# Two transformer layers with attention and top-2-of-8 expert feed-forward

A Trainium2 kernel in raw Bass, and a series of changes to it. Each change is traced through the code, then its result is given.

The kernel runs eight batches of 256 tokens through two layers; each layer does attention, picks two of eight experts per token, scatters rows to `dispatch` buffers, runs 40 expert tiles and combines the results. The sync queue loads tiles and context, TensorE multiplies and transposes into the eight banks of `ps`, ScalarE evacuates banks and takes exponentials, VectorE does maxima, reciprocals and low-half subtractions, and gpsimd does normalising products, weight splitting and indirect DMAs. Each engine has its own program, written as Python functions that emit some batches straight-line with integer indices and others inside a `Fori` loop with a register index. Order between engines comes only from semaphores: names in `once` count over the whole kernel, and names in `twice` have a per-layer total that `after` adds as the offset for layer 1.

## The inputs

The reference program's inputs, by name, type and shape:

~~~text
x: float32 [8, 256, 128]
ctx_1024: float32 [8, 256, 128]
mask_Bx16xS2_ik1: int32 [8, 16, 256]
L0_xattn_Wq: float32 [128, 128]
L0_xattn_bq: float32 [128]
L0_xattn_Wk: float32 [128, 128]
L0_xattn_bk: float32 [128]
L0_xattn_Wv: float32 [128, 128]
L0_xattn_bv: float32 [128]
L0_ffn_W_router: float32 [128, 8]
L0_ffn_b_router: float32 [8]
L0_ffn_W1: float32 [8, 128, 512]
L0_ffn_b1: float32 [8, 512]
L0_ffn_W2: float32 [8, 512, 128]
L0_ffn_b2: float32 [8, 128]
L1_xattn_w_q: float32 [1024, 128]
L1_xattn_w_k: float32 [1024, 128]
L1_xattn_w_v: float32 [1024, 128]
L1_xattn_w_o: float32 [128, 1024]
L1_ffn_W_gate: float32 [128, 8]
L1_ffn_Wg: float32 [8, 128, 352]
L1_ffn_Wu: float32 [8, 128, 352]
L1_ffn_Wd: float32 [8, 352, 128]
~~~

## The kernel

This version passes the check below. Parts that the changes do not touch are left out, as marked.

~~~python
from contextlib import ExitStack
import numpy as np
import concourse.bass as bass
import concourse.mybir as mybir
from concourse.alu_op_type import AluOpType as ALU
F32, F32R, BF16 = mybir.dt.float32, mybir.dt.float32r, mybir.dt.bfloat16
I32, U32 = mybir.dt.int32, mybir.dt.uint32
ACT = mybir.ActivationFunctionType
AX = mybir.AxisListType.X
P = 128
B, S, D, H = 8, 256, 128, 16
QT = S // P
T = B * S
TT = T // P
DK0 = D // H
DK1 = 64
HB = 4
G = H // HB
M1 = H // 2
E, TOPK = 8, 2
F0, F1 = 512, 352
C0 = F0 // P
C1 = -(-F1 // P)
FP1 = C1 * P
NTILE = 40
REGION = T + P
ROWS = E * REGION + P
PAY = D + 1
NOWHERE = 5000
EPS = 1e-5
# ... lines 31 to 41 left out
CF = _n
# ... lines 43 to 47 left out
CB = _n
def constants():
# ... lines 50 to 55 left out
    f[:, slice(*_c["choice"])] = np.tile(np.arange(E), TOPK)
# ... lines 57 to 65 left out
    b[:, slice(*_b["causal"])] = np.tile(np.where(p[None, :] > p[:, None], -MASKED1, 0), (1, 2))
# ... lines 67 to 73 left out
def program(nc, a, out):
    xs = [nc.dram_tensor(f"dispatch{n}", (ROWS, PAY), F32, kind="Internal").ap() for n in range(2)]
    yc = [nc.dram_tensor(f"results{n}", (TOPK * T, D), F32, kind="Internal").ap() for n in range(2)]
    with ExitStack() as ctx:
        def sb(name, shape, dt=F32):
            return ctx.enter_context(nc.sbuf_tensor(name, shape, dt))
        ps = ctx.enter_context(nc.psum_tensor("ps", [P, 8, 512], F32))
# ... lines 81 to 144 left out
        def cst(name):
            return cf[:, slice(*_c[name])]
        def cstb(name):
            return cb[:, slice(*_b[name])]
# ... lines 149 to 170 left out
        ot1 = work[:, 15360:17408].rearrange("p (m n) -> p m n", m=M1)
        xt = work[:, 0:4 * PAY].rearrange("p (r n) -> p r n", r=4)
        he = work[:, 1024:2048].rearrange("p (r n) -> p r n", r=2)
        ht = work[:, 2048:3072].rearrange("p (r n) -> p r n", r=2)
        hb = work[:, 3072:4096].rearrange("p (r n) -> p r n", r=2)
        ye = work[:, 4096:4096 + 4 * D].rearrange("p (r n) -> p r n", r=4)
        sg = work[:, 5120:5120 + 2 * F1].rearrange("p (r n) -> p r n", r=2)
        yfin = work[:, 8192:12288].rearrange("p (c t d) -> p c t d", c=TOPK, t=TT)
        once = """consts_in bias_in xa_in xb_in wv_in wr_in wo_in b1_in b2_in mask_in
            st_in0 st_in1 wqk_in wqk_hi he_pad wqk_split wup_split st_split w2_in wd_in
            cb_ready mask_ready v0_clear v0_ready bias_ready blank_set blank_ready slots_blank0 slots_blank1
            qk_chi v_evac a_psum a_max mt_psum qm_ready b_psum b_exp ot_psum o_rec o_mul base_set mx_clear
            s_psum s_max s_nb s_exp s_rec s_norm pt_psum pt_evac v1_evac op_psum wl_hi wl_split fin_in0 fin_in1 fin_in2 fin_in3 fin_one fin_sum out_done
            passed_sp passed_ve passed_po""".split()
        twice = dict(ctx_in0=64, ctx_in1=64, ctx_hi=B, ctx_split=B, ln_stats0=4 * B, ln_stats1=4 * B, rs_chain0=14 * B, rs_chain1=14 * B, rs_ready0=B, rs_ready1=B, xn_ready=B, xt_psum=B, x_hi=B, x_split=B,
                     qk_psum=4 * B, qk_ready=4 * B, v_psum=B, pv_psum=4 * B, pv_evac=2 * B, x_add=2 * B,
                     pay_ready=B, pay_dest=2 * B, pay_copy=B, t2_psum=B, t2_evac=B, lg_psum=B, lg_done=B, top_done=5 * B,
                     hot_done=B, hotb_done=B, diff_done=B, exp_done=B, wts_den=B, wts_one=B, wts_done=B, pfx_psum=B,
                     pos_done=B, slot_chain=3 * B, slot_ready=B, sent0=256, sent1=256, table=19, table_ready=1, ends_ready=1,
                     e_x=NTILE, e_xhi=NTILE, e_xlo=NTILE, e_h=NTILE, e_hs=0, e_hcopy=NTILE, e_ht=NTILE,
                     e_htev=NTILE, e_y=NTILE, e_yev=NTILE, e_dst=NTILE, comb_one=B, comb=B, y_in0=128, y_in1=128)
        for k in range(4):
            twice.update({f"xe_in{k}": 4 * NTILE, f"es_out{k}": 4 * NTILE})
        s = {n: ctx.enter_context(nc.semaphore(n)) for n in [*once, *twice]}
        def after(l, name, count):
            return s[name], count + l * twice[name]
        block = ctx.enter_context(nc.Block())
        def settle(eng):
            eng.sem_inc(s[{nc.sync: "passed_sp", nc.vector: "passed_ve"}.get(eng, "passed_po")], 1)
        def no(b):
            return 2 * b[0] + b[1]
        def par(b):
            return b[1] % 2
        def half(b):
            return b[0] + b[1] // 2
        def off(b, d):
            return (b[0], b[1] + d)
        def tno(t):
            return 4 * t[0] + t[1]
        def tq(t):
            return t[0] + t[1] // 4
        def pipeline(eng, prologue, body, epilogue):
            prologue()
            body((0, 0), True, False)
            with eng.Fori(0, 3) as i:
                body((i, 1), True, True)
                body((i, 2), True, True)
            body((0, 7), False, True)
            epilogue((0, 7))
        def ahead(b, d):
            return not isinstance(b[0], int) or 0 <= no(b) + d < B
        def need(eng, sem, count):
            if not (isinstance(count, int) and count <= 0):
                eng.wait_ge(sem, count)
        def batches(eng, body):
            body((0, -1))
            body((0, 0))
            with eng.Fori(0, 2) as i:
                body((i, 1))
                body((i, 2))
            for k in (5, 6, 7, 8):
                body((0, k))
        def steps(eng, step, begin=lambda i: None):
            table = begin(0)
            for k in range(4):
# ... lines 236 to 241 left out
            for k in range(3):
                step((0, NTILE + k), NTILE + k, table)
        def experts_of(eng, l, i):
            return eng.value_load(tile_e[0:1, l, bass.ds(i, 1)], min_val=0, max_val=8 ** 6 - 1)
        def expert(table, t, d):
            return (table >> (3 * (t[1] % 4 - d + 3))) & 7
# ... lines 248 to 250 left out
        def _(sp):
# ... lines 252 to 269 left out
            def context(l, c):
                sp.wait_ge(*after(l, "v_psum", (no(c) - 1) * (4 if l else 1)))
                settle(sp)
                sp.wait_ge(*after(l, "ctx_split", no(c) - 1))
                settle(sp)
                sp.dma_start(ct[:, par(c), :], a["ctxT"][:, bass.ds(no(c) * S, S)]).then_inc(s[f"ctx_in{par(c)}"], 16)
# ... lines 276 to 297 left out
            def results(l, c):
                for ch in range(TOPK):
                    src = yc[l][bass.ds(ch * T + no(c) * S, S), :].rearrange("(t p) d -> p t d", p=P)
                    sp.dma_start(ybuf[:, par(c), ch, :, :], src).then_inc(s[f"y_in{par(c)}"], 16)
            def all_out(l):
                for k in range(4):
                    sp.wait_ge(*after(l, f"es_out{k}", 16 * (NTILE // 4)))
            tiles(0)
            all_out(0)
            for k in range(2):
                results(0, (0, k))
                sp.dma_start(ct[:, k, :], a["ctxT"][:, k * S:(k + 1) * S]).then_inc(s[f"ctx_in{k}"], 16)
            sp.dma_start(w_dn[:, 0:E * C1 * D], a["wd"]).then_inc(s["wd_in"], 16)
            with sp.Fori(0, 3) as i:
                for k in (2, 3):
                    sp.wait_ge(*after(0, "comb", no((i, k)) - 1))
                    settle(sp)
                    results(0, (i, k))
                    context(1, (i, k))
            tiles(1)
            all_out(1)
            for q in range(4):
                for ch in range(TOPK):
                    src = yc[1][ch * T + q * T // 4:ch * T + (q + 1) * T // 4, :].rearrange("(t p) d -> p t d", p=P)
                    sp.dma_start(yfin[:, ch, q * TT // 4:(q + 1) * TT // 4, :], src).then_inc(s[f"fin_in{q}"], 16)
        @block.tensor
        def _(pe):
            m = ps[:, 7, :]
            def transpose_x(l, c, free):
                if free:
                    pe.wait_ge(*free)
                pe.wait_ge(*after(l, "xn_ready", no(c) + 1))
# ... lines 330 to 470 left out
                        prefix(0, d, None)
            transpose_x(0, (0, 0), None)
            pe.wait_ge(s["cb_ready"], 16)
            pe.wait_ge(s["wqk_split"], 1)
            pe.wait_ge(s["mask_ready"], 1)
            pe.wait_ge(s["wv_in"], 32)
            pe.wait_ge(s["wr_in"], 48)
            project0((0, 0), 0)
            project0((0, 0), 1)
            batches(pe, body0)
            def experts(l):
                pe.wait_ge(*after(l, "table_ready", 1))
                pe.wait_ge(s["wup_split"], E if l == 0 else 3 * E)
                pe.wait_ge(s["wd_in" if l else "w2_in"], 16)
                pe.wait_ge(*after(l, "pos_done", B))
                if l == 1:
                    pe.wait_ge(s["he_pad"], 1)
                cc, ff = (C1, F1) if l else (C0, F0)
                def step(t, known, table):
                    e_up = expert(table, t, 1) if live(known, 1) else None
                    e_dn = expert(table, t, 3) if live(known, 3) else None
                    if live(known, 0):
                        pe.wait_ge(*after(l, f"xe_in{t[1] % 4}", 16 * (tq(t) + 1)))
                        if known:
                            pe.wait_ge(*after(l, "e_xlo", tno(t)))
                        pe.transpose(ps[:, 0, 0:P], xt[:, t[1] % 4, 0:D], ident).then_inc(s["e_x"], 1)
                    if live(known, 1):
                        u = off(t, -1)
                        pe.wait_ge(*after(l, "e_xlo", tno(u) + 1))
                        if known > 2:
                            pe.wait_ge(*after(l, "e_hcopy", tno(u) - 1))
                        for half_ in range(2 if l else 1):
                            bk = 1 + 2 * par(u) + half_ if l else 1 + par(u)
                            for n, (i, j) in enumerate(((0, 0), (1, 0), (0, 1))):
                                w = w_up[:, bass.ds(e_up * (ff * (4 if l else 2)) + (2 * half_ + j) * ff, ff)]
                                mm = pe.matmul(ps[:, bk, 0:ff], ex[:, par(u), i, :], w, start=(n == 0), stop=(n == 2))
                        mm.then_inc(s["e_h"], 1)
                    if live(known, 2):
                        u = off(t, -2)
                        pe.wait_ge(*after(l, "e_hcopy", tno(u) + 1))
                        if known > 3:
                            pe.wait_ge(*after(l, "e_htev", tno(u) - 1))
                        for k in range(cc):
                            tr = pe.transpose(ps[:, 5 + par(u), k * P:(k + 1) * P], he[:, par(u), k * P:(k + 1) * P], ident)
                        tr.then_inc(s["e_ht"], 1)
                    if live(known, 3):
                        u = off(t, -3)
                        pe.wait_ge(*after(l, "e_htev", tno(u) + 1))
                        if known > 3:
                            pe.wait_ge(*after(l, "e_yev", tno(u)))
                        for k in range(cc):
                            mm = pe.matmul(ps[:, 7, 0:D], ht[:, par(u), k * P:(k + 1) * P],
                                           w_dn[:, bass.ds(e_dn * (cc * D) + k * D, D)], start=(k == 0), stop=(k == cc - 1))
                        mm.then_inc(s["e_y"], 1)
                steps(pe, step, lambda i: experts_of(pe, l, i))
# ... lines 526 to 548 left out
            def scores1(b, pp, first):
                if pp == 0:
                    pe.wait_ge(*after(1, "qk_ready", 8 * no(b) + 8))
                if not (first and pp < 2):
                    pe.wait_ge(s["s_exp"], 8 * no(b) + pp - 1)
                for e in range(2):
                    bk = ps[:, 2 * (pp % 2) + e, :]
# ... lines 556 to 560 left out
                    mm = pe.matmul(bk[:, 0:3 * P].rearrange("p (c n) -> p c n", c=3)[:, 0:3:2, :], cstb("ident"),
                                   cstb("causal").rearrange("p (c n) -> p c n", c=2), start=False, stop=True,
                                   skip_group_check=True)
                mm.then_inc(s["s_psum"], 1)
            def turn1(b, pp, first):
                n = 8 * no(b) + pp
                pe.wait_ge(s["s_norm"], n + 1)
                if not (first and pp == 0):
                    pe.wait_ge(s["pt_evac"], n)
                for e in range(2):
                    for k in range(3):
                        tr = pe.transpose(ps[:, 4 + e, k * P:(k + 1) * P], p1[:, pp % 2, e, k * P:(k + 1) * P], ident)
                tr.then_inc(s["pt_psum"], 1)
            def mix1(b, pp, first):
                n = 8 * no(b) + pp
                pe.wait_ge(s["pt_evac"], n + 1)
                if pp == 0:
                    pe.wait_ge(s["v1_evac"], 4 * no(b) + 4)
                if pp % 2 == 0 and not (first and pp == 0):
                    pe.wait_ge(*after(1, "pv_evac", 4 * no(b) + pp // 2))
# ... lines 581 to 589 left out
            def output1(b, free):
                pe.wait_ge(*free)
                pe.wait_ge(*after(1, "pv_evac", 4 * no(b) + 4))
                for t in range(QT):
                    for k in range(M1):
                        mm = pe.matmul(m[:, t * P:(t + 1) * P], ot1[:, k, t * P:(t + 1) * P], wo1[:, k, :],
                                       start=(k == 0), stop=(k == M1 - 1))
                mm.then_inc(s["op_psum"], 1)
            pe.wait_ge(s["wl_split"], 3)
            pe.wait_ge(s["wo_in"], 16)
# ... lines 600 to 657 left out
            def epilogue1(b):
                mix1(b, 5, False)
                for pp in (6, 7):
                    turn1(b, pp, False)
                    mix1(b, pp, False)
                output1(b, after(1, "pos_done", no(b)))
                transpose_t2(1, b, None)
                logits(1, b, None)
                prefix(1, b, None)
# ... lines 667 to 669 left out
        def _(act):
            act.dma_start(stage[:, 0, :], a["wqk"]).then_inc(s["wqk_in"], 16)
            act.dma_start(bias0[:, :, :], a["bias0"]).then_inc(s["bias_in"], 16)
            act.dma_start(maskraw, a["mask"]).then_inc(s["mask_in"], 16)
            m = ps[:, 7, :]
            def x_high(l, c):
                act.wait_ge(*after(l, "xt_psum", no(c) + 1))
                act.activation(hl[:, par(c), 0, 0, :], m[:, 0:S], ACT.Copy).then_inc(s["x_hi"], 1)
            def low_base(c, u):
                w, gp = 1 - u % 2, u // 2
# ... lines 680 to 691 left out
            def take_out0(b, hf):
                act.wait_ge(*after(0, "pv_psum", 4 * no(b) + 2 * hf + 2))
                act.activation(ot0[:, par(b), 2 * hf:2 * hf + 2, :], ps[:, 6, :].rearrange("p (g n) -> p g n", g=2),
                               ACT.Copy).then_inc(s["pv_evac"], 1)
            def t2_out(l, b):
                act.wait_ge(*after(l, "t2_psum", no(b) + 1))
                act.activation(xnt[:, :], m[:, 0:S], ACT.Copy).then_inc(s["t2_evac"], 1)
            def weight_exp(l, b):
                act.wait_ge(*after(l, "diff_done", no(b) + 1))
                act.activation(edl[:, :], dlt[:, :], ACT.Exp).then_inc(s["exp_done"], 1)
            act.wait_ge(s["wqk_in"], 16)
            act.activation(wqk[:, :, 0, :], stage[:, 0, :].rearrange("p (w n) -> p w n", w=2), ACT.Copy).then_inc(s["wqk_hi"], 1)
            act.wait_ge(s["mask_in"], 16)
            act.activation(maskb[:, :, :], maskraw, ACT.Copy).then_inc(s["mask_ready"], 1)
            act.wait_ge(s["consts_in"], 16)
            act.wait_ge(s["bias_ready"], 2)
# ... lines 708 to 730 left out
            def experts(l):
                def step(t, known, table):
                    if live(known, 0):
                        act.wait_ge(*after(l, "e_x", tno(t) + 1))
                        if known > 1:
                            act.wait_ge(*after(l, "e_h", tno(t) - 1))
                        act.activation(ex[:, par(t), 0, :], ps[:, 0, 0:P], ACT.Copy).then_inc(s["e_xhi"], 1)
                    if live(known, 1):
                        u = off(t, -1)
                        act.wait_ge(*after(l, "e_h", tno(u) + 1))
                        if l == 0:
                            if known > 2:
                                act.wait_ge(*after(l, "e_ht", tno(u) - 1))
                            act.activation(he[:, par(u), :], ps[:, 1 + par(u), :], ACT.Copy).then_inc(s["e_hcopy"], 1)
                        else:
                            if known > 2:
                                act.wait_ge(*after(l, "e_hcopy", tno(u) - 1))
                            act.activation(sg[:, par(u), :], ps[:, 1 + 2 * par(u), 0:F1], ACT.Silu).then_inc(s["e_hs"], 1)
                steps(act, step)
            for w in range(3):
                act.wait_ge(s[f"st_in{w % 2}"], 16 * (E // 2 + 1 + w // 2))
                act.activation(w1p[:, w, 0, :], stage[:, w % 2, :], ACT.Copy).then_inc(s["wl_hi"], 1)
            experts(0)
            def qk_out(c, u, bank=7):
                act.wait_ge(*after(1, "qk_psum", 8 * no(c) + u + 1))
                dst = (kt1 if u // 4 else qt1)[:, par(c), 2 * (u % 4):2 * (u % 4) + 2, :]
                act.activation(dst, ps[:, bank, :].rearrange("p (k n) -> p k n", k=2), ACT.Copy).then_inc(s["qk_ready"], 1)
            def v_out(c, n, bank=7):
                t, hf = divmod(n, 2)
                act.wait_ge(*after(1, "v_psum", 4 * no(c) + n + 1))
                act.activation(v1[:, par(c), t, hf * 512:(hf + 1) * 512], ps[:, bank, :], ACT.Copy).then_inc(s["v1_evac"], 1)
            def exps1(b, pp, first):
                n = 8 * no(b) + pp
                act.wait_ge(s["s_nb"], n + 1)
                if not (first and pp < 2):
                    act.wait_ge(s["pt_psum"], n - 1)
                    act.wait_ge(s["s_rec"], n - 1)
                for e in range(2):
                    bk = ps[:, 2 * (pp % 2) + e, :]
                    for t, cols in ((0, slice(0, P)), (1, slice(P, 3 * P))):
                        ac = act.activation(p1[:, pp % 2, e, cols], bk[:, cols], ACT.Exp, scale=SC1,
                                            bias=nb1[:, pp % 2, e, t:t + 1], accum_out=rs1[:, pp % 2, e, t:t + 1])
                ac.then_inc(s["s_exp"], 1)
            def take_out1(b, k, first=False):
                act.wait_ge(*after(1, "pv_psum", 8 * no(b) + 2 * k + 2))
                if k == 0 and not first:
                    act.wait_ge(s["op_psum"], no(b))
                act.activation(ot1[:, 2 * k:2 * k + 2, :], ps[:, 6, :].rearrange("p (k n) -> p k n", k=2),
                               ACT.Copy).then_inc(s["pv_evac"], 1)
            def prologue1():
                c = (0, 0)
# ... lines 782 to 785 left out
                    v_out(c, n, 4 + n)
            def body1(b, ahead, behind):
                first = no(b) == 0 if isinstance(b[0], int) else False
                c, d = off(b, 1), off(b, -1)
                for p in range(M1):
                    if ahead:
                        if p == 0:
                            x_high(1, c)
                        elif p in (1, 2, 3, 4):
                            qk_out(c, {1: 1, 2: 3, 3: 5, 4: 6}[p])
                        elif p in (5, 6):
                            v_out(c, 2 * p - 10)
                    exps1(b, p, first)
                    if p in (0, 2) and behind:
                        take_out1(d, 2 + p // 2)
                    if p in (4, 6):
                        take_out1(b, p // 2 - 2, first)
                    if ahead and p in (0, 1, 2, 4):
                        qk_out(c, {0: 0, 1: 2, 2: 4, 4: 7}[p])
                    if p == 6 and behind:
                        t2_out(1, d)
                    if ahead and p in (5, 7):
                        v_out(c, p // 2 * 2 - 3)
                    if p == 7 and behind:
                        weight_exp(1, d)
            def epilogue1(b):
                take_out1(b, 2)
                take_out1(b, 3)
                t2_out(1, b)
                weight_exp(1, b)
            pipeline(act, prologue1, body1, epilogue1)
            experts(1)
            for q in range(4):
                act.wait_ge(s["fin_sum"], q + 1)
                dst = out[q * T // 4:(q + 1) * T // 4, :].rearrange("(t p) d -> p t d", p=P)
                act.dma_start(dst, x_sb[:, q * TT // 4:(q + 1) * TT // 4, :]).then_inc(s["out_done"], 16)
            act.wait_ge(s["out_done"], 64)
        @block.vector
        def _(ve):
# ... lines 825 to 843 left out
            def norm_in(l, c, used=True):
                if used:
                    ve.wait_ge(*after(l, "xt_psum", no(c) - 1))
                normalise(l, c, 0, lambda t: xn[:, par(c), t, :], "xn_ready")
# ... lines 848 to 851 left out
            def x_low(l, c):
                ve.wait_ge(*after(l, "x_hi", no(c) + 1))
                ve.tensor_tensor(hl[:, par(c), 0, 1, :], m[:, 0:S], hl[:, par(c), 0, 0, :], ALU.subtract).then_inc(s["x_split"], 1)
            def qk0(c, u):
                w, gp = 1 - u % 2, u // 2
# ... lines 857 to 892 left out
            def choose(l, b, parts=range(6)):
# ... lines 894 to 906 left out
                if 2 in parts:
                    ve.wait_ge(*after(l, "top_done", 5 * n + 2))
                    settle(ve)
                    for t in range(QT):
                        ve.max_index(topi[:, t, :], top[:, t, :], lg[:, t, :]).then_inc(s["top_done"], 1)
                    ve.tensor_tensor(dlt[:, :], top[:, :, 1], top[:, :, 0], ALU.subtract).then_inc(s["diff_done"], 1)
                if 3 in parts:
                    ve.wait_ge(*after(l, "top_done", 5 * n + 4))
# ... lines 915 to 924 left out
            def weigh(l, b, parts=range(3)):
                n = no(b)
                w = wts[:, l, bass.ds(QT * n, QT), :]
                if 0 in parts:
                    ve.wait_ge(*after(l, "exp_done", n + 1))
                    ve.tensor_scalar(den[:, :], edl[:, :], 1.0, None, ALU.add).then_inc(s["wts_den"], 1)
                if 1 in parts:
                    ve.wait_ge(*after(l, "wts_den", n + 1))
                    ve.reciprocal(w[:, :, 0], den[:, :]).then_inc(s["wts_one"], 1)
                if 2 in parts:
                    ve.wait_ge(*after(l, "wts_one", n + 1))
                    ve.tensor_tensor(w[:, :, 1], edl[:, :], w[:, :, 0], ALU.mult).then_inc(s["wts_done"], 1)
# ... lines 937 to 1083 left out
            def experts(l):
                if l == 0:
                    ve.wait_ge(s["b1_in"], 16)
                    ve.wait_ge(s["b2_in"], 16)
                else:
                    ve.memset(he[:, :, F1:FP1], 0.0).then_inc(s["he_pad"], 1)
                def step(t, known, table):
                    e2 = expert(table, t, 2) if l == 0 and live(known, 2) else None
                    e3 = expert(table, t, 3) if l == 0 and live(known, 3) else None
                    if live(known, 0):
                        ve.wait_ge(*after(l, "e_xhi", tno(t) + 1))
                        ve.tensor_tensor(ex[:, par(t), 1, :], ps[:, 0, 0:P], ex[:, par(t), 0, :], ALU.subtract).then_inc(s["e_xlo"], 1)
                    if l == 1 and live(known, 1):
                        u = off(t, -1)
                        ve.wait_ge(*after(l, "e_hs", tno(u) + 1))
                        if known > 2:
                            ve.wait_ge(*after(l, "e_ht", tno(u) - 1))
                        ve.tensor_tensor(he[:, par(u), 0:F1], sg[:, par(u), :], ps[:, 2 + 2 * par(u), 0:F1], ALU.mult).then_inc(s["e_hcopy"], 1)
                    if live(known, 2):
                        u = off(t, -2)
                        ve.wait_ge(*after(l, "e_ht", tno(u) + 1))
                        if known > 3:
                            ve.wait_ge(*after(l, "e_y", tno(u) - 1))
                        if l == 0:
                            for k in range(C0):
                                b1 = b1t[:, bass.ds(e2, 1), k]
                                op = ve.tensor_scalar(ht[:, par(u), k * P:(k + 1) * P], ps[:, 5 + par(u), k * P:(k + 1) * P],
                                                      b1, 0.0, ALU.add, ALU.max)
                            op.then_inc(s["e_htev"], 1)
                        else:
                            ve.tensor_copy(ht[:, par(u), 0:FP1], ps[:, 5 + par(u), 0:FP1]).then_inc(s["e_htev"], 1)
                    if live(known, 3):
                        u = off(t, -3)
                        ve.wait_ge(*after(l, "e_y", tno(u) + 1))
                        if not (known < 4 or (isinstance(u[0], int) and tno(u) < 4)):
                            ve.wait_ge(*after(l, f"es_out{u[1] % 4}", 16 * tq(u)))
                        if l == 0:
                            ve.tensor_tensor(ye[:, u[1] % 4, :], ps[:, 7, 0:D], b2_bc[:, bass.ds(e3 * D, D)], ALU.add).then_inc(s["e_yev"], 1)
                        else:
                            ve.tensor_copy(ye[:, u[1] % 4, :], ps[:, 7, 0:D]).then_inc(s["e_yev"], 1)
                steps(ve, step, (lambda i: None) if l else (lambda i: experts_of(ve, l, i)))
            for w in range(3):
                ve.wait_ge(s["wl_hi"], w + 1)
                ve.tensor_tensor(w1p[:, w, 1, :], stage[:, w % 2, :], w1p[:, w, 0, :], ALU.subtract).then_inc(s["wl_split"], 1)
            experts(0)
            def combine(l, c):
# ... lines 1130 to 1140 left out
            def enter1(c):
                combine(0, c)
                stats(1, c, 0)
            def row_max1(b, pp, first):
                n = 8 * no(b) + pp
                r = pp % 2
                ve.wait_ge(s["s_psum"], n + 1)
                ve.tensor_reduce(mx1[:, r, :, :], ps[:, 2 * r:2 * r + 2, 0:3 * P].rearrange("p h (c n) -> p h c n", c=3),
                                 AX, ALU.max).then_inc(s["s_max"], 1)
                ve.wait_ge(s["s_max"], 2 * n + 1)
                ve.tensor_tensor(mx1[:, r, :, 1], mx1[:, r, :, 1], mx1[:, r, :, 2], ALU.max).then_inc(s["s_max"], 1)
                ve.wait_ge(s["s_max"], 2 * n + 2)
                if not (first and pp < 2):
                    ve.wait_ge(s["s_exp"], n - 1)
                ve.tensor_scalar(nb1[:, r, :, :], mx1[:, r, :, 0:2], -SC1, None, ALU.mult).then_inc(s["s_nb"], 1)
            def recip1(b, pp, first):
                n = 8 * no(b) + pp
                r = pp % 2
                ve.wait_ge(s["s_exp"], n + 1)
                if not (first and pp < 2):
                    ve.wait_ge(s["s_norm"], n - 1)
                ve.reciprocal(rc1[:, r, :, :], rs1[:, r, :, :]).then_inc(s["s_rec"], 1)
            def pt_out(b, pp, first):
                n = 8 * no(b) + pp
                ve.wait_ge(s["pt_psum"], n + 1)
                if not (first and pp < 2):
                    ve.wait_ge(*after(1, "pv_psum", n - 1))
                ve.tensor_copy(pt1[:, pp % 2, :, :], ps[:, 4:6, 0:3 * P]).then_inc(s["pt_evac"], 1)
            def attend1(b):
                ve.wait_ge(s["op_psum"], no(b) + 1)
                for t in range(QT):
                    ve.tensor_tensor(tokens(b, t), tokens(b, t), m[:, t * P:(t + 1) * P], ALU.add).then_inc(s["x_add"], 1)
                ve.wait_ge(*after(1, "x_add", 2 * no(b) + 2))
            def body1(b, ahead, behind, more=True):
                first = no(b) == 0 if isinstance(b[0], int) else False
                c, d = off(b, 1), off(b, -1)
                for p in range(M1):
                    if p == 4 and behind:
                        attend1(d)
                    if p == 6 and behind:
                        norm_out(1, d, not (isinstance(d[0], int) and no(d) < 2))
                    if p == 0 and ahead:
                        x_low(1, c)
                    if p == 7 and behind:
                        choose(1, d, (0,))
                    row_max1(b, p, first)
                    if p >= 1:
                        recip1(b, p - 1, first)
                    elif behind:
                        recip1(d, 7, False)
                    if p == 4 and behind:
                        stats(1, d, 1)
                    if p == 7 and behind:
                        choose(1, d, range(1, 6))
                    if p >= 2:
                        pt_out(b, p - 2, first)
                    elif behind:
                        pt_out(d, 6 + p, False)
                    if p == 1 and more:
                        enter1(off(b, 2))
                    if p == 4 and more:
                        norm_in(1, off(b, 2))
                    if p == 7 and behind:
                        place(1, d)
                        weigh(1, d)
            def epilogue1(b):
                recip1(b, 7, False)
                pt_out(b, 6, False)
                pt_out(b, 7, False)
                attend1(b)
                stats(1, b, 1)
                norm_out(1, b, True)
                choose(1, b)
                place(1, b)
                table(1)
                weigh(1, b)
# ... lines 1217 to 1230 left out
            for q in range(4):
                ve.wait_ge(s[f"fin_in{q}"], 16 * TOPK)
                for ch in range(TOPK):
# ... lines 1234 to 1236 left out
                    if ch == 0:
                        op.then_inc(s["fin_one"], 1)
                        ve.wait_ge(s["fin_one"], q + 1)
                op.then_inc(s["fin_sum"], 1)
        @block.gpsimd
        def _(po):
# ... lines 1243 to 1247 left out
            def context_split(l, c):
                po.wait_ge(*after(l, f"ctx_in{par(c)}", 16 * (half(c) + 1)))
                settle(po)
                po.tensor_copy(hl[:, par(c), 1, 0, :], ct[:, par(c), :]).then_inc(s["ctx_hi"], 1)
                po.wait_ge(*after(l, "ctx_hi", no(c) + 1))
                po.tensor_tensor(hl[:, par(c), 1, 1, :], ct[:, par(c), :], hl[:, par(c), 1, 0, :], ALU.subtract).then_inc(s["ctx_split"], 1)
            def inverse_root(l, c, z):
                n0, ch = 14 * no(c), f"rs_chain{z}"
                k = 0
                v, vh, y, t = var[:, z, :], varh[:, z, :], rstd[:, z, :], rsq[:, z, :]
                def link(op):
                    nonlocal k
                    k += 1
                    op.then_inc(s[ch], 1)
                    po.wait_ge(*after(l, ch, n0 + k))
                    settle(po)
                po.wait_ge(*after(l, f"ln_stats{z}", 4 * no(c) + 4))
                settle(po)
                link(po.tensor_scalar(v, mv[:, z, :, 1], EPS, None, ALU.add))
                link(po.tensor_scalar(vh, v, -0.5, None, ALU.mult))
                link(po.tensor_scalar(y.bitcast(I32), v.bitcast(I32), -0.5, float(0x5F3759DF), ALU.mult, ALU.add))
                for n in range(3):
                    link(po.tensor_tensor(t, y, y, ALU.mult))
                    link(po.tensor_tensor(t, t, vh, ALU.mult))
                    link(po.tensor_scalar(t, t, 1.5, None, ALU.add))
                    op = po.tensor_tensor(y, t, y, ALU.mult)
                    if n < 2:
                        link(op)
                op.then_inc(s[f"rs_ready{z}"], 1)
# ... lines 1277 to 1282 left out
            had = [0, 0]
            def load(q, src, n):
                po.dma_start(stage[:, q % 2, 0:n], src(q)).then_inc(s[f"st_in{q % 2}"], 16)
                had[q % 2] += 1
            def split_piece(src, n, q, more):
                if more:
                    load(q + 1, src, n)
                po.wait_ge(s[f"st_in{q % 2}"], 16 * had[q % 2])
                hi, lo, st = w_up[:, 2 * q * n:(2 * q + 1) * n], w_up[:, (2 * q + 1) * n:(2 * q + 2) * n], stage[:, q % 2, 0:n]
                po.tensor_copy(hi, st).then_inc(s["st_split"], 1)
                split[0] += 1
                po.wait_ge(s["st_split"], split[0])
                po.tensor_tensor(lo, st, hi, ALU.subtract).then_inc(s["wup_split"], 1)
                po.wait_ge(s["wup_split"], split[0])
            split = [0]
            def piece0(q):
                return a["w1"][:, q * F0:(q + 1) * F0]
            def piece1(q):
                return a["wgu"][:, q * F1:(q + 1) * F1]
            def send(l, b):
                po.wait_ge(*after(l, "pay_ready", no(b) + 1))
                settle(po)
                for t in range(QT):
                    po.tensor_copy(pay[:, par(b), t, :, D].bitcast(U32),
                                   dest[:, bass.ds(QT * no(b) + t, 1), :].rearrange("p a c -> p (a c)")).then_inc(s["pay_dest"], 1)
                po.tensor_copy(pay[:, par(b), :, 1, 0:D], pay[:, par(b), :, 0, 0:D]).then_inc(s["pay_copy"], 1)
                po.wait_ge(*after(l, "pay_dest", 2 * no(b) + 2))
                po.wait_ge(*after(l, "pay_copy", no(b) + 1))
                po.wait_ge(*after(l, "slot_ready", no(b) + 1))
                settle(po)
                for t in range(QT):
                    for ch in range(TOPK):
                        po.indirect_dma_start(xs[l], bass.IndirectOffsetOnAxis(ap=sloti[:, par(b), t, ch:ch + 1], axis=0),
                                              pay[:, par(b), t, ch, :], None, bounds_check=ROWS - 1,
                                              oob_is_err=False).then_inc(s[f"sent{par(b)}"], 16)
            def sends(l, body):
                po.wait_ge(s[f"slots_blank{l}"], 16)
                body((0, 0), True, False)
                with po.Fori(0, 2) as i:
                    for k in (1, 2):
                        body((i, k), True, True)
                for b in (5, 6, 7):
                    body((0, b), b < 6, True)
            def body0(b):
                if ahead(b, 2):
                    need(po, *after(0, "qk_psum", 4 * no(b) + 4))
                    settle(po)
                    context_split(0, off(b, 2))
                if ahead(b, -1):
                    inverse_root(0, off(b, -1), 1)
                if ahead(b, 3):
                    inverse_root(0, off(b, 3), 0)
                if ahead(b, -1):
                    send(0, off(b, -1))
                if isinstance(b[0], int) and no(b) in (0, 5):
                    q0 = E // 2 * (no(b) // 5)
                    load(q0, piece0, F0)
                    for q in range(q0, q0 + E // 2):
                        split_piece(piece0, F0, q, q + 1 < q0 + E // 2)
                if isinstance(b[0], int) and no(b) == 6:
                    for w in range(2):
                        po.dma_start(stage[:, w, :], a["w1p"][:, w * 1024:(w + 1) * 1024]).then_inc(s[f"st_in{w}"], 16)
                        had[w] += 1
            po.wait_ge(s["slots_blank0"], 16)
            batches(po, body0)
            po.wait_ge(s["wl_split"], 1)
            po.dma_start(stage[:, 0, :], a["w1p"][:, 2048:3072]).then_inc(s["st_in0"], 16)
            had[0] += 1
            def experts(l):
                def scatter(u):
                    po.wait_ge(*after(l, "e_dst", tno(u) + 1))
                    po.wait_ge(*after(l, "e_yev", tno(u) + 1))
                    settle(po)
                    k = u[1] % 4
                    po.indirect_dma_start(yc[l], bass.IndirectOffsetOnAxis(ap=dsti[:, k:k + 1], axis=0), ye[:, k, :], None,
                                          bounds_check=TOPK * T - 1, oob_is_err=False).then_inc(s[f"es_out{k}"], 16)
                def step(t, known, table):
                    if live(known, 3):
                        scatter(off(t, -3))
                    if live(known, 0):
                        k = t[1] % 4
                        po.wait_ge(*after(l, f"xe_in{k}", 16 * (tq(t) + 1)))
                        if not (known < 4):
                            po.wait_ge(*after(l, f"es_out{k}", 16 * tq(t)))
                            settle(po)
                        po.tensor_copy(dsti[:, k:k + 1], xt[:, k, D:PAY].bitcast(U32)).then_inc(s["e_dst"], 1)
                steps(po, step)
            experts(0)
            context_split(1, (0, 0))
            def norm1(b, pp):
                n = 8 * no(b) + pp
                r = pp % 2
                po.wait_ge(s["s_rec"], n + 1)
                po.tensor_tensor(p1[:, r, :, 0:P], p1[:, r, :, 0:P], rc1[:, r, :, 0:1].broadcast_to([P, 2, P]), ALU.mult)
                po.tensor_tensor(p1[:, r, :, P:3 * P], p1[:, r, :, P:3 * P], rc1[:, r, :, 1:2].broadcast_to([P, 2, 2 * P]),
                                 ALU.mult).then_inc(s["s_norm"], 1)
            def body1(b, more, behind):
                q0 = {0: 0, 5: 4, 6: 8, 7: 12}.get(no(b)) if isinstance(b[0], int) else None
                if q0 is not None:
                    load(q0, piece1, F1)
                for pp in range(M1):
                    norm1(b, pp)
                    if pp == 2 and more:
                        inverse_root(1, off(b, 2), 0)
                    if pp == 3 and behind:
                        inverse_root(1, off(b, -1), 1)
                    if pp == 4 and more:
                        po.wait_ge(*after(1, "v_psum", 4 * no(b) + 4))
                        settle(po)
                        context_split(1, off(b, 2))
                    if q0 is not None and pp < 4:
                        split_piece(piece1, F1, q0 + pp, pp < 3)
                if behind:
                    send(1, off(b, -1))
            inverse_root(1, (0, 0), 0)
            context_split(1, (0, 1))
            inverse_root(1, (0, 1), 0)
            po.wait_ge(s["wl_split"], 3)
            sends(1, body1)
            inverse_root(1, (0, 7), 1)
            send(1, (0, 7))
            experts(1)
    return nc
_OUT = (B, S, D)
def kernel(**inputs):
    import concourse.bacc as bacc
    from concourse.bass_utils import run_bass_kernel_spmd
    v = {n: np.asarray(x) for n, x in inputs.items()}
    f, cbv = constants()
    bands = np.zeros((2, G, P), np.float32)
    wband = np.zeros((2, G, P, D), np.float32)
    for w, n in ((0, "q"), (1, "k")):
        for h in range(H):
# ... lines 1416 to 1451 left out
    a = {n: nc.dram_tensor(f"in_{n}", x.shape, mybir.dt.from_np(x.dtype), kind="ExternalInput").ap() for n, x in arrays.items()}
    out = nc.dram_tensor("out_0", (T, D), F32, kind="ExternalOutput").ap()
# ... lines 1454 to 1457 left out
~~~

## The check

Each version is built for the chip and then run in the instruction-level simulator with its race detector on. The run must end, and the outputs must be finite and agree with the reference within bounds. A version can fail by a data race (a PSUM bank conflict among them), a semaphore race, a deadlock, NaN or inf, wrong values, a read of memory that it has not written, or a refusal by the build. The simulator fills memory that was never written with NaN and refuses most reads of bytes that still belong to an earlier tile.

## Change 1, to the kernel above

This one passes the check and is taken as given; later changes start from it.

~~~diff
--- before.py
+++ after.py
@@ -217,6 +217,11 @@
                 body((i, 2), True, True)
             body((0, 7), False, True)
             epilogue((0, 7))
+        def pieces(b):
+            q0 = {0: 0, 5: 4, 6: 8, 7: 12}.get(no(b)) if isinstance(b[0], int) else None
+            return [] if q0 is None else list(range(q0, q0 + 4))
+        def piece_parts(q):
+            return stage[:, q % 2, 0:F1], w_up[:, 2 * q * F1:(2 * q + 1) * F1], w_up[:, (2 * q + 1) * F1:(2 * q + 2) * F1]
         def ahead(b, d):
             return not isinstance(b[0], int) or 0 <= no(b) + d < B
         def need(eng, sem, count):
~~~

## Change 2, on top of change 1

~~~diff
--- before.py
+++ after.py
@@ -180,7 +180,7 @@
             st_in0 st_in1 wqk_in wqk_hi he_pad wqk_split wup_split st_split w2_in wd_in
             cb_ready mask_ready v0_clear v0_ready bias_ready blank_set blank_ready slots_blank0 slots_blank1
             qk_chi v_evac a_psum a_max mt_psum qm_ready b_psum b_exp ot_psum o_rec o_mul base_set mx_clear
-            s_psum s_max s_nb s_exp s_rec s_norm pt_psum pt_evac v1_evac op_psum wl_hi wl_split fin_in0 fin_in1 fin_in2 fin_in3 fin_one fin_sum out_done
+            s_psum s_max s_nb s_exp s_rec s_norm pt_psum pt_evac v1_evac op_psum wl_hi wl_split up_in0 up_in1 up_hi up_lo fin_in0 fin_in1 fin_in2 fin_in3 fin_one fin_sum out_done
             passed_sp passed_ve passed_po""".split()
         twice = dict(ctx_in0=64, ctx_in1=64, ctx_hi=B, ctx_split=B, ln_stats0=4 * B, ln_stats1=4 * B, rs_chain0=14 * B, rs_chain1=14 * B, rs_ready0=B, rs_ready1=B, xn_ready=B, xt_psum=B, x_hi=B, x_split=B,
                      qk_psum=4 * B, qk_ready=4 * B, v_psum=B, pv_psum=4 * B, pv_evac=2 * B, x_add=2 * B,
@@ -485,7 +485,7 @@
             batches(pe, body0)
             def experts(l):
                 pe.wait_ge(*after(l, "table_ready", 1))
-                pe.wait_ge(s["wup_split"], E if l == 0 else 3 * E)
+                pe.wait_ge(s["up_lo" if l else "wup_split"], 2 * E if l else E)
                 pe.wait_ge(s["wd_in" if l else "w2_in"], 16)
                 pe.wait_ge(*after(l, "pos_done", B))
                 if l == 1:
@@ -764,6 +764,12 @@
                 t, hf = divmod(n, 2)
                 act.wait_ge(*after(1, "v_psum", 4 * no(c) + n + 1))
                 act.activation(v1[:, par(c), t, hf * 512:(hf + 1) * 512], ps[:, bank, :], ACT.Copy).then_inc(s["v1_evac"], 1)
+            def load_piece(q):
+                if q:
+                    act.wait_ge(s["wl_split"] if q == 1 else s["up_lo"], 3 if q == 1 else q - 1)
+                act.dma_start(stage[:, q % 2, 0:F1], a["wgu"][:, q * F1:(q + 1) * F1]).then_inc(s[f"up_in{q % 2}"], 16)
+            act.wait_ge(s["wl_split"], 3)
+            load_piece(0)
             def exps1(b, pp, first):
                 n = 8 * no(b) + pp
                 act.wait_ge(s["s_nb"], n + 1)
@@ -800,6 +806,8 @@
                             qk_out(c, {1: 1, 2: 3, 3: 5, 4: 6}[p])
                         elif p in (5, 6):
                             v_out(c, 2 * p - 10)
+                    if p == 7 and ahead:
+                        v_out(c, 3)
                     exps1(b, p, first)
                     if p in (0, 2) and behind:
                         take_out1(d, 2 + p // 2)
@@ -809,10 +817,16 @@
                         qk_out(c, {0: 0, 1: 2, 2: 4, 4: 7}[p])
                     if p == 6 and behind:
                         t2_out(1, d)
-                    if ahead and p in (5, 7):
-                        v_out(c, p // 2 * 2 - 3)
+                    if p == 5 and ahead:
+                        v_out(c, 1)
                     if p == 7 and behind:
                         weight_exp(1, d)
+                    for q in pieces(b)[p:p + 1]:
+                        if q + 1 < 2 * E:
+                            load_piece(q + 1)
+                        act.wait_ge(s[f"up_in{q % 2}"], 16 * (q // 2 + 1))
+                        st, hi, _ = piece_parts(q)
+                        act.activation(hi, st, ACT.Copy).then_inc(s["up_hi"], 1)
             def epilogue1(b):
                 take_out1(b, 2)
                 take_out1(b, 3)
@@ -1205,6 +1219,10 @@
                         enter1(off(b, 2))
                     if p == 4 and more:
                         norm_in(1, off(b, 2))
+                    for q in pieces(b)[p:p + 1]:
+                        ve.wait_ge(s["up_hi"], q + 1)
+                        st, hi, lo = piece_parts(q)
+                        ve.tensor_tensor(lo, st, hi, ALU.subtract).then_inc(s["up_lo"], 1)
                     if p == 7 and behind:
                         place(1, d)
                         weigh(1, d)
@@ -1302,15 +1320,14 @@
             split = [0]
             def piece0(q):
                 return a["w1"][:, q * F0:(q + 1) * F0]
-            def piece1(q):
-                return a["wgu"][:, q * F1:(q + 1) * F1]
-            def send(l, b):
+            def pack(l, b):
                 po.wait_ge(*after(l, "pay_ready", no(b) + 1))
                 settle(po)
                 for t in range(QT):
                     po.tensor_copy(pay[:, par(b), t, :, D].bitcast(U32),
                                    dest[:, bass.ds(QT * no(b) + t, 1), :].rearrange("p a c -> p (a c)")).then_inc(s["pay_dest"], 1)
                 po.tensor_copy(pay[:, par(b), :, 1, 0:D], pay[:, par(b), :, 0, 0:D]).then_inc(s["pay_copy"], 1)
+            def send(l, b):
                 po.wait_ge(*after(l, "pay_dest", 2 * no(b) + 2))
                 po.wait_ge(*after(l, "pay_copy", no(b) + 1))
                 po.wait_ge(*after(l, "slot_ready", no(b) + 1))
@@ -1338,6 +1355,7 @@
                 if ahead(b, 3):
                     inverse_root(0, off(b, 3), 0)
                 if ahead(b, -1):
+                    pack(0, off(b, -1))
                     send(0, off(b, -1))
                 if isinstance(b[0], int) and no(b) in (0, 5):
                     q0 = E // 2 * (no(b) // 5)
@@ -1382,9 +1400,6 @@
                 po.tensor_tensor(p1[:, r, :, P:3 * P], p1[:, r, :, P:3 * P], rc1[:, r, :, 1:2].broadcast_to([P, 2, 2 * P]),
                                  ALU.mult).then_inc(s["s_norm"], 1)
             def body1(b, more, behind):
-                q0 = {0: 0, 5: 4, 6: 8, 7: 12}.get(no(b)) if isinstance(b[0], int) else None
-                if q0 is not None:
-                    load(q0, piece1, F1)
                 for pp in range(M1):
                     norm1(b, pp)
                     if pp == 2 and more:
@@ -1395,8 +1410,8 @@
                         po.wait_ge(*after(1, "v_psum", 4 * no(b) + 4))
                         settle(po)
                         context_split(1, off(b, 2))
-                    if q0 is not None and pp < 4:
-                        split_piece(piece1, F1, q0 + pp, pp < 3)
+                    if pp == 6 and behind:
+                        pack(1, off(b, -1))
                 if behind:
                     send(1, off(b, -1))
             inverse_root(1, (0, 0), 0)
@@ -1405,6 +1420,7 @@
             po.wait_ge(s["wl_split"], 3)
             sends(1, body1)
             inverse_root(1, (0, 7), 1)
+            pack(1, (0, 7))
             send(1, (0, 7))
             experts(1)
     return nc
~~~

Layer 1's `wgu` loading and splitting moves from gpsimd to the scalar and vector engines, `send` is divided into `pack` and `send`, and `v_out(c, 3)` moves before `exps1`. Two things are to be checked: whether `pieces` receives integer batches from `pipeline` such that all sixteen pieces raise `up_hi` and `up_lo`, and whether `load_piece` refills a `stage` half only after its last reader.

The scalar engine runs `pipeline(act, prologue1, body1, epilogue1)`, where only `(0, 0)` and `(0, 7)` have an integer `b[0]`; `Fori(0, 3)` hands over batches 1 to 6 with a register. There `pieces` yields 0 to 3 in batch 0, nothing in batches 1 to 6, and 12 to 15 in batch 7. So `up_hi` stops at 4.

The vector engine's next piece after 3 is 4, 8 or 12, in pair 0 of its batch, behind `ve.wait_ge(s["up_hi"], q + 1)` for at least 5. `recip1(b, 0)`, issued at `p == 1`, never raises `s_rec`, on which gpsimd's `norm1(b, 0)` waits; in batch 5 that count is 41. No later `row_max1` raises `s_nb`, so the scalar engine holds at `exps1(b, 1)` and adds nothing to `up_hi`. In batch 7 itself, `load_piece(13)` would want `up_lo` at 12 with four pieces split.

`load_piece(q)` from 2 on waits for `up_lo` at `q - 1`, after the last reader of that `stage` half, and pieces 0 and 1 wait for `wl_split` at 3. The refills are ordered; the circle through `up_hi` remains.

Verdict: it deadlocks.

Result: the version deadlocked.

~~~text
DeadlockException: Deadlock detected!
simulate(): machine quiescent with 26 timeline(s) still parked — deadlock:
  core 0 I-10854: parked on SemWait { wait: SyncWait { sync_type: semaphore, id: 146, ant_name: Some("s_rec"), wait_mode: sem_ge_imm, wait_value: Some(41), wait_reg: None }, receive_overhead_ns: 35 }
  core 0 I-10855: parked on DeviceAcquire { device: Engine { engine: Pool, component: WAIT_STAGE }, role: OTHER, parts: DeviceParts { mask: 65535, mode: 0 } }
  core 0 I-10857: parked on DeviceAcquire { device: Engine { engine: Pool, component: WAIT_STAGE }, role: OTHER, parts: DeviceParts { mask: 65535, mode: 0 } }
  core 0 I-10858: parked on DeviceAcquire { device: Engine { engine: Pool, component: WAIT_STAGE }, role: OTHER, parts: DeviceParts { mask: 65535, mode: 0 } }
[cut]
~~~

## Change 3, on top of change 1

~~~diff
--- before.py
+++ after.py
@@ -212,10 +212,11 @@
         def pipeline(eng, prologue, body, epilogue):
             prologue()
             body((0, 0), True, False)
-            with eng.Fori(0, 3) as i:
+            with eng.Fori(0, 2) as i:
                 body((i, 1), True, True)
                 body((i, 2), True, True)
-            body((0, 7), False, True)
+            for k in (5, 6, 7):
+                body((0, k), k < 7, True)
             epilogue((0, 7))
         def pieces(b):
             q0 = {0: 0, 5: 4, 6: 8, 7: 12}.get(no(b)) if isinstance(b[0], int) else None
~~~

In `pipeline`, the `Fori` loop is shortened to two rounds, and batches 5, 6 and 7 are emitted as straight-line calls with integer indices. Two things are to be checked: whether each of the eight batches still runs once, in order, with its former second and third arguments, and whether the branches on `isinstance(b[0], int)` keep every wait count right in the peeled batches.

`no` gives 2i + k, so `Fori(0, 2)` with k = 1 and 2 emits batches 1, 2, 3, 4, and the straight calls emit 5, 6, 7, between `body((0, 0), True, False)` and `epilogue((0, 7))`. In the version it starts from, a third round gave 5 and 6 with `True, True`, and `(0, 7)` had `False, True`. `k < 7` yields True, True, False, so each batch runs once, in order, with its old arguments.

The new index pairs name the same slots. `par` is 1 for `(2, 1)` and `(0, 5)`, and 0 for `(2, 2)` and `(0, 6)`; `half` is 2 and 3 in both forms. `off` moves only the second index, so `off((0, 5), -1)` is batch 4.

The scalar engine's `first` is False for a register index, and `no(b) == 0` is also False for 5, 6 and 7, so no wait is dropped. In batch 5, pair 0, n is 40 either way: `s_nb` at 41, `pt_psum` and `s_rec` at 39. `take_out1(b, 0, first)` still waits for `op_psum` at 5. Thresholds become constants of equal value.

Verdict: it passes the check.

Result: the version passed the check.

## Change 4, on top of change 1

~~~diff
--- before.py
+++ after.py
@@ -180,7 +180,7 @@
             st_in0 st_in1 wqk_in wqk_hi he_pad wqk_split wup_split st_split w2_in wd_in
             cb_ready mask_ready v0_clear v0_ready bias_ready blank_set blank_ready slots_blank0 slots_blank1
             qk_chi v_evac a_psum a_max mt_psum qm_ready b_psum b_exp ot_psum o_rec o_mul base_set mx_clear
-            s_psum s_max s_nb s_exp s_rec s_norm pt_psum pt_evac v1_evac op_psum wl_hi wl_split fin_in0 fin_in1 fin_in2 fin_in3 fin_one fin_sum out_done
+            s_psum s_max s_nb s_exp s_rec s_norm pt_psum pt_evac v1_evac op_psum wl_hi wl_split up_in0 up_in1 up_hi up_lo fin_in0 fin_in1 fin_in2 fin_in3 fin_one fin_sum out_done
             passed_sp passed_ve passed_po""".split()
         twice = dict(ctx_in0=64, ctx_in1=64, ctx_hi=B, ctx_split=B, ln_stats0=4 * B, ln_stats1=4 * B, rs_chain0=14 * B, rs_chain1=14 * B, rs_ready0=B, rs_ready1=B, xn_ready=B, xt_psum=B, x_hi=B, x_split=B,
                      qk_psum=4 * B, qk_ready=4 * B, v_psum=B, pv_psum=4 * B, pv_evac=2 * B, x_add=2 * B,
@@ -313,12 +313,21 @@
                 results(0, (0, k))
                 sp.dma_start(ct[:, k, :], a["ctxT"][:, k * S:(k + 1) * S]).then_inc(s[f"ctx_in{k}"], 16)
             sp.dma_start(w_dn[:, 0:E * C1 * D], a["wd"]).then_inc(s["wd_in"], 16)
+            def load_piece(q):
+                if q >= 2:
+                    sp.wait_ge(s["up_lo"], q - 1)
+                sp.dma_start(stage[:, q % 2, 0:F1], a["wgu"][:, q * F1:(q + 1) * F1]).then_inc(s[f"up_in{q % 2}"], 16)
+            sp.wait_ge(s["wl_split"], 3)
+            for q in range(4):
+                load_piece(q)
             with sp.Fori(0, 3) as i:
                 for k in (2, 3):
                     sp.wait_ge(*after(0, "comb", no((i, k)) - 1))
                     settle(sp)
                     results(0, (i, k))
                     context(1, (i, k))
+            for q in range(4, 2 * E):
+                load_piece(q)
             tiles(1)
             all_out(1)
             for q in range(4):
@@ -485,7 +494,7 @@
             batches(pe, body0)
             def experts(l):
                 pe.wait_ge(*after(l, "table_ready", 1))
-                pe.wait_ge(s["wup_split"], E if l == 0 else 3 * E)
+                pe.wait_ge(s["up_lo" if l else "wup_split"], 2 * E if l else E)
                 pe.wait_ge(s["wd_in" if l else "w2_in"], 16)
                 pe.wait_ge(*after(l, "pos_done", B))
                 if l == 1:
@@ -800,6 +809,8 @@
                             qk_out(c, {1: 1, 2: 3, 3: 5, 4: 6}[p])
                         elif p in (5, 6):
                             v_out(c, 2 * p - 10)
+                    if p == 7 and ahead:
+                        v_out(c, 3)
                     exps1(b, p, first)
                     if p in (0, 2) and behind:
                         take_out1(d, 2 + p // 2)
@@ -809,10 +820,14 @@
                         qk_out(c, {0: 0, 1: 2, 2: 4, 4: 7}[p])
                     if p == 6 and behind:
                         t2_out(1, d)
-                    if ahead and p in (5, 7):
-                        v_out(c, p // 2 * 2 - 3)
+                    if p == 5 and ahead:
+                        v_out(c, 1)
                     if p == 7 and behind:
                         weight_exp(1, d)
+                    for q in pieces(b)[p:p + 1]:
+                        act.wait_ge(s[f"up_in{q % 2}"], 16 * (q // 2 + 1))
+                        st, hi, _ = piece_parts(q)
+                        act.activation(hi, st, ACT.Copy).then_inc(s["up_hi"], 1)
             def epilogue1(b):
                 take_out1(b, 2)
                 take_out1(b, 3)
@@ -1205,6 +1220,10 @@
                         enter1(off(b, 2))
                     if p == 4 and more:
                         norm_in(1, off(b, 2))
+                    for q in pieces(b)[p:p + 1]:
+                        ve.wait_ge(s["up_hi"], q + 1)
+                        st, hi, lo = piece_parts(q)
+                        ve.tensor_tensor(lo, st, hi, ALU.subtract).then_inc(s["up_lo"], 1)
                     if p == 7 and behind:
                         place(1, d)
                         weigh(1, d)
@@ -1302,15 +1321,14 @@
             split = [0]
             def piece0(q):
                 return a["w1"][:, q * F0:(q + 1) * F0]
-            def piece1(q):
-                return a["wgu"][:, q * F1:(q + 1) * F1]
-            def send(l, b):
+            def pack(l, b):
                 po.wait_ge(*after(l, "pay_ready", no(b) + 1))
                 settle(po)
                 for t in range(QT):
                     po.tensor_copy(pay[:, par(b), t, :, D].bitcast(U32),
                                    dest[:, bass.ds(QT * no(b) + t, 1), :].rearrange("p a c -> p (a c)")).then_inc(s["pay_dest"], 1)
                 po.tensor_copy(pay[:, par(b), :, 1, 0:D], pay[:, par(b), :, 0, 0:D]).then_inc(s["pay_copy"], 1)
+            def send(l, b):
                 po.wait_ge(*after(l, "pay_dest", 2 * no(b) + 2))
                 po.wait_ge(*after(l, "pay_copy", no(b) + 1))
                 po.wait_ge(*after(l, "slot_ready", no(b) + 1))
@@ -1338,6 +1356,7 @@
                 if ahead(b, 3):
                     inverse_root(0, off(b, 3), 0)
                 if ahead(b, -1):
+                    pack(0, off(b, -1))
                     send(0, off(b, -1))
                 if isinstance(b[0], int) and no(b) in (0, 5):
                     q0 = E // 2 * (no(b) // 5)
@@ -1382,9 +1401,6 @@
                 po.tensor_tensor(p1[:, r, :, P:3 * P], p1[:, r, :, P:3 * P], rc1[:, r, :, 1:2].broadcast_to([P, 2, 2 * P]),
                                  ALU.mult).then_inc(s["s_norm"], 1)
             def body1(b, more, behind):
-                q0 = {0: 0, 5: 4, 6: 8, 7: 12}.get(no(b)) if isinstance(b[0], int) else None
-                if q0 is not None:
-                    load(q0, piece1, F1)
                 for pp in range(M1):
                     norm1(b, pp)
                     if pp == 2 and more:
@@ -1395,8 +1411,8 @@
                         po.wait_ge(*after(1, "v_psum", 4 * no(b) + 4))
                         settle(po)
                         context_split(1, off(b, 2))
-                    if q0 is not None and pp < 4:
-                        split_piece(piece1, F1, q0 + pp, pp < 3)
+                    if pp == 6 and behind:
+                        pack(1, off(b, -1))
                 if behind:
                     send(1, off(b, -1))
             inverse_root(1, (0, 0), 0)
@@ -1405,6 +1421,7 @@
             po.wait_ge(s["wl_split"], 3)
             sends(1, body1)
             inverse_root(1, (0, 7), 1)
+            pack(1, (0, 7))
             send(1, (0, 7))
             experts(1)
     return nc
~~~

Layer 1's `wgu` loads move to the sync queue and their split to the scalar and vector engines, with `pack` separated from `send` and `v_out(c, 3)` moved earlier. Two things are to be checked: whether the `up_lo` waits in `load_piece` can be met before the `results` transfers queued behind them are needed, and whether `pipeline` passes `pieces` integer batches covering all sixteen pieces.

The sync queue issues `load_piece(0)` to `load_piece(3)` before its `Fori`. Piece 2 waits for `up_lo` at 1 and piece 3 for 2. Only that later `Fori` issues `results(0, (i, k))` for batch 2, since the earlier loop over `range(2)` fetched batches 0 and 1.

In layer 1's batch 0 the vector engine splits piece 0 in pair 0, so `up_lo` is 1. In pair 1 `enter1(off(b, 2))` precedes the `pieces` loop, and its `combine(0, c)` consumes batch 2's rows of `ybuf`. Those rows wait behind `load_piece(3)`, which wants `up_lo` at 2, and the second increment is piece 1, behind that same `enter1`. The circle is closed. `recip1(b, 1)` at `p == 2` never runs, so gpsimd's `norm1` for pair 1 waits for `s_rec` at 2.

`pipeline` gives the scalar engine integers only for batches 0 and 7, so `pieces` covers 0 to 3 and 12 to 15, eight of sixteen. That second fault needs later batches, and the queues are already stopped in batch 0.

Verdict: it deadlocks.

Result: the version deadlocked.

~~~text
DeadlockException: Deadlock detected!
simulate(): machine quiescent with 25 timeline(s) still parked — deadlock:
  core 0 I-10253: parked on SemWait { wait: SyncWait { sync_type: semaphore, id: 146, ant_name: Some("s_rec"), wait_mode: sem_ge_imm, wait_value: Some(2), wait_reg: None }, receive_overhead_ns: 35 }
  core 0 I-10254: parked on DeviceAcquire { device: Engine { engine: Pool, component: WAIT_STAGE }, role: OTHER, parts: DeviceParts { mask: 65535, mode: 0 } }
  core 0 I-10256: parked on DeviceAcquire { device: Engine { engine: Pool, component: WAIT_STAGE }, role: OTHER, parts: DeviceParts { mask: 65535, mode: 0 } }
  core 0 I-10257: parked on DeviceAcquire { device: Engine { engine: Pool, component: WAIT_STAGE }, role: OTHER, parts: DeviceParts { mask: 65535, mode: 0 } }
[cut]
~~~
